# A change to a kernel

A Trainium2 kernel in Tile for eight cores. Each change is traced through the code before it is run; then its result is given, and at the end why.

## The inputs

From the reference program:

~~~python
kernel_name = 'mk_xattn_ffn_d1_seqx_r4_da4cec'
~~~

The reference program's inputs, by name, type and shape, before any split over the cores:

~~~text
x: bfloat16 [16, 100, 256]
ctx_1024: bfloat16 [16, 361, 256]
L0_xattn_Wq: bfloat16 [256, 256]
L0_xattn_bq: bfloat16 [256]
L0_xattn_Wk: bfloat16 [256, 256]
L0_xattn_bk: bfloat16 [256]
L0_xattn_Wv: bfloat16 [256, 256]
L0_xattn_bv: bfloat16 [256]
L0_xattn_Wo: bfloat16 [256, 256]
L0_xattn_bo: bfloat16 [256]
L0_ffn_gate_w: bfloat16 [32, 256]
L0_ffn_gate_bias: bfloat16 [32]
L0_ffn_w_gate: bfloat16 [32, 128, 256]
L0_ffn_w_up: bfloat16 [32, 128, 256]
L0_ffn_w_down: bfloat16 [32, 256, 128]
L0_ffn_sh_gate: bfloat16 [256, 256]
L0_ffn_sh_up: bfloat16 [256, 256]
L0_ffn_sh_down: bfloat16 [256, 256]
~~~

## The kernel

This version passes the check below. Lines that stand in the diff are not repeated here, as marked.

~~~python
import concourse.bass as bass
import concourse.tile as tile
from concourse import mybir
from concourse.libnrt import get_dma_mask_from_physical, logical_to_physical_core_id
F32 = mybir.dt.float32
BF = mybir.dt.bfloat16
FH = mybir.dt.float16
ACT = mybir.ActivationFunctionType
# ... lines 9 to 14 stand in the diff
def input_shard_spec():
    eight = ("core_a", "core_b", "hbm")
    return {
        "x": (eight, None, None),
        "ctx_1024": (eight, None, None),
        "L0_ffn_w_gate": (eight, None, None),
        "L0_ffn_w_up": (eight, None, None),
        "L0_ffn_w_down": (eight, None, None),
    }
def kernel(tc, ins, outs):
    nc = tc.nc
    out = outs[0]
    V, S, G, PE, SP = nc.vector, nc.scalar, nc.gpsimd, nc.tensor, nc.sync
    with tc.tile_pool(name="cst", bufs=1) as cst, \
            tc.tile_pool(name="wk", bufs=2) as wk, \
# ... lines 30 to 91 stand in the diff
        for j in range(4):
            V.memset(one[32 * j:32 * j + 16, 0:1], 1.0)
# ... lines 94 to 139 stand in the diff
                    PE.matmul(ps[:, 200 * m:200 * m + 200], wkk[:, c, 128 * m:128 * m + 128], ctT[:, c, :],
                              start=c == 0, stop=c == 1)
            for p in range(2):
# ... lines 143 to 160 stand in the diff
                    PE.matmul(ps[:, T * m:T * m + T], wq[:, c, 128 * m:128 * m + 128], xnT[b][:, c, :],
                              start=c == 0, stop=c == 1)
            for p in range(2):
# ... lines 164 to 379 stand in the diff
            V.tensor_tensor(out=ob[b][:].rearrange("t (h c) -> t c h", c=2),
# ... lines 381 to 409 stand in the diff
~~~

## The check

Each version is built for the chip and then run in the instruction-level simulator with its race detector on. The run must end, and the outputs must be finite and agree with the reference within bounds. A version can fail by a data race, a semaphore race, a deadlock, NaN or inf, wrong values, a read of memory that it has not written, or a refusal by the build. The simulator fills memory that was never written with NaN and refuses most reads of bytes that still belong to an earlier tile. Tile gives a tile its slot at its first write; tiles of one tag take their slots in the order in which the code first writes them, while other ready work may be reordered; a deadlock over slots is found when the kernel is built.

## Change 1, to the kernel above

~~~diff
--- before.py
+++ after.py
@@ -9,6 +9,7 @@
 ALU = mybir.AluOpType
 AX = mybir.AxisListType
 ALL = [list(range(8))]
+ENG = mybir.EngineType
 NEG = -1e30
 T = 100
 NE = 4
@@ -30,62 +31,55 @@
             tc.tile_pool(name="ex", bufs=9) as exp_, \
             tc.tile_pool(name="psA", bufs=4, space=bass.MemoryType.PSUM) as psA, \
             tc.tile_pool(name="psB", bufs=2, space=bass.MemoryType.PSUM) as psB, \
-            tc.tile_pool(name="psY", bufs=2, space=bass.MemoryType.PSUM) as psY:
+            tc.tile_pool(name="psY", bufs=2, space=bass.MemoryType.PSUM) as psY, \
+            tc.manual_schedule(engines={ENG.PE, ENG.DVE, ENG.Activation, ENG.Pool, ENG.SP}):
         def bank(pool, dt=F32):
             return pool.tile([128, 512 if dt == F32 else 1024], dt, name="bank")
-        xt = cst.tile([T, 2, 256], BF, name="xt")
-        SP.dma_start(out=xt[:], in_=ins["x"][:, :, :].rearrange("b t d -> t b d"))
-        cx = cst.tile([T, 2, 256], BF, name="cx")
-        S.dma_start(out=cx[:], in_=ins["ctx_1024"][:, 0:T, :].rearrange("b t d -> t b d"))
-        def square(name, eng, src, rows="(c p) n -> p c n"):
-            t = cst.tile([128, 2, 256], BF, name=name)
-            eng.dma_start(out=t[:], in_=ins[src][:, :].rearrange(rows, **({"p": 128} if "p) n" in rows else {})))
+        steps = []
+        def at(t, fn, *args):
+            steps.append((t, len(steps), fn, args))
+        def load(eng, name, shape, src):
+            t = cst.tile(shape, BF, name=name)
+            eng.dma_start(out=t[:], in_=src)
             return t
-        wkk = square("wkk", SP, "L0_xattn_Wk")
-        wng = cst.tile([128, NE, 256], BF, name="wng")
-        S.dma_start(out=wng[:], in_=ins["L0_ffn_w_gate"][:, :, :].rearrange("e i h -> i e h"))
-        wq = square("wq", SP, "L0_xattn_Wq")
-        wnu = cst.tile([128, NE, 256], BF, name="wnu")
-        S.dma_start(out=wnu[:], in_=ins["L0_ffn_w_up"][:, :, :].rearrange("e i h -> i e h"))
-        wnd = cst.tile([128, NE, 2, 128], BF, name="wnd")
-        SP.dma_start(out=wnd[:], in_=ins["L0_ffn_w_down"][:, :, :].rearrange("e (p c) i -> p e c i", c=2))
+        W = {n: ins["L0_" + n] for n in ("xattn_Wq", "xattn_Wk", "xattn_Wv", "xattn_Wo", "xattn_bq", "xattn_bk",
+                                         "xattn_bv", "xattn_bo", "ffn_gate_w", "ffn_gate_bias", "ffn_w_gate",
+                                         "ffn_w_up", "ffn_w_down", "ffn_sh_gate", "ffn_sh_up", "ffn_sh_down")}
         bqk = cst.tile([128, 2, 2], BF, name="bqk")
-        SP.dma_start(out=bqk[:, :, 0], in_=ins["L0_xattn_bq"][:].rearrange("(c p) -> p c", p=128))
-        SP.dma_start(out=bqk[:, :, 1], in_=ins["L0_xattn_bk"][:].rearrange("(c p) -> p c", p=128))
-        wv = square("wv", SP, "L0_xattn_Wv")
-        bvb = cst.tile([T, 256], BF, name="bvb")
-        SP.dma_start(out=bvb[:], in_=ins["L0_xattn_bv"][:].unsqueeze(0).to_broadcast([T, 256]))
-        wo = square("wo", SP, "L0_xattn_Wo")
-        bob = cst.tile([T, 256], BF, name="bob")
-        SP.dma_start(out=bob[:], in_=ins["L0_xattn_bo"][:].unsqueeze(0).to_broadcast([T, 256]))
-        gwn = cst.tile([32, 256], BF, name="gwn")
-        SP.dma_start(out=gwn[:], in_=ins["L0_ffn_gate_w"][:, :])
-        gbb = cst.tile([T, 32], BF, name="gbb")
-        SP.dma_start(out=gbb[:], in_=ins["L0_ffn_gate_bias"][:].unsqueeze(0).to_broadcast([T, 32]))
-        sng = cst.tile([128, 2, 256], BF, name="sng")
-        SP.dma_start(out=sng[:], in_=ins["L0_ffn_sh_gate"][:, :].rearrange("(s i) h -> i s h", i=128))
-        snu = cst.tile([128, 2, 256], BF, name="snu")
-        SP.dma_start(out=snu[:], in_=ins["L0_ffn_sh_up"][:, :].rearrange("(s i) h -> i s h", i=128))
-        snd = cst.tile([128, 2, 256], BF, name="snd")
-        SP.dma_start(out=snd[:], in_=ins["L0_ffn_sh_down"][:, :].rearrange("(p c) i -> p c i", c=2))
+        xt = load(SP, "xt", [T, 2, 256], ins["x"][:, :, :].rearrange("b t d -> t b d"))
+        cx = load(S, "cx", [T, 2, 256], ins["ctx_1024"][:, 0:T, :].rearrange("b t d -> t b d"))
+        wkk = load(SP, "wkk", [128, 2, 256], W["xattn_Wk"][:, :].rearrange("(c p) n -> p c n", p=128))
+        wng = load(S, "wng", [128, NE, 256], W["ffn_w_gate"][:, :, :].rearrange("e i h -> i e h"))
+        G.dma_start(out=bqk[:, :, 0], in_=W["xattn_bq"][:].rearrange("(c p) -> p c", p=128))
+        G.dma_start(out=bqk[:, :, 1], in_=W["xattn_bk"][:].rearrange("(c p) -> p c", p=128))
+        wnu = load(SP, "wnu", [128, NE, 256], W["ffn_w_up"][:, :, :].rearrange("e i h -> i e h"))
+        wnd = load(SP, "wnd", [128, NE, 2, 128], W["ffn_w_down"][:, :, :].rearrange("e (p c) i -> p e c i", c=2))
+        wq = load(SP, "wq", [128, 2, 256], W["xattn_Wq"][:, :].rearrange("(c p) n -> p c n", p=128))
+        wv = load(SP, "wv", [128, 2, 256], W["xattn_Wv"][:, :].rearrange("(c p) n -> p c n", p=128))
+        bvb = load(SP, "bvb", [T, 256], W["xattn_bv"][:].unsqueeze(0).to_broadcast([T, 256]))
+        wo = load(SP, "wo", [128, 2, 256], W["xattn_Wo"][:, :].rearrange("(c p) n -> p c n", p=128))
+        bob = load(SP, "bob", [T, 256], W["xattn_bo"][:].unsqueeze(0).to_broadcast([T, 256]))
+        gwn = load(SP, "gwn", [32, 256], W["ffn_gate_w"][:, :])
+        gbb = load(SP, "gbb", [T, 32], W["ffn_gate_bias"][:].unsqueeze(0).to_broadcast([T, 32]))
+        sng = load(SP, "sng", [128, 2, 256], W["ffn_sh_gate"][:, :].rearrange("(s i) h -> i s h", i=128))
+        snu = load(SP, "snu", [128, 2, 256], W["ffn_sh_up"][:, :].rearrange("(s i) h -> i s h", i=128))
+        snd = load(SP, "snd", [128, 2, 256], W["ffn_sh_down"][:, :].rearrange("(p c) i -> p c i", c=2))
         idf = cst.tile([128, 128], F32, name="idf")
         V.memset(idf[:], 0.0)
-        half = cst.tile([T, 2], F32, name="half")
-        V.memset(half[:], -0.5)
         mkq = cst.tile([T, T], BF, name="mkq")
         V.memset(mkq[:], 0.0)
         mkk = cst.tile([T, T], BF, name="mkk")
         V.memset(mkk[:], 0.0)
+        half = cst.tile([T, 2], F32, name="half")
+        V.memset(half[:], -0.5)
+        warm = cst.tile([T, 2], F32, name="warm")
+        S.activation(out=warm[:], in_=half[:], func=ACT.Exp)
         G.affine_select(out=idf[:], in_=idf[:], compare_op=ALU.not_equal, fill=1.0, base=0,
                         pattern=[[-1, 128]], channel_multiplier=1)
         G.affine_select(out=mkq[:], in_=mkq[:], compare_op=ALU.is_ge, fill=NEG, base=0,
                         pattern=[[-1, T]], channel_multiplier=1)
         G.affine_select(out=mkk[:], in_=mkk[:], compare_op=ALU.is_ge, fill=NEG, base=0,
                         pattern=[[1, T]], channel_multiplier=-1)
-        idb = cst.tile([128, 128], BF, name="idb")
-        V.tensor_copy(out=idb[:], in_=idf[:])
-        idh = cst.tile([128, 128], FH, name="idh")
-        V.tensor_copy(out=idh[:], in_=idf[:])
         one = cst.tile([128, 2], F32, name="one")
         V.memset(one[:, 0:1], 0.0)
         V.memset(one[:, 1:2], 1.0)
@@ -94,46 +88,56 @@
             V.memset(one[32 * j:32 * j + 16, 1:2], 0.0)
         oneq = cst.tile([128, 2], F32, name="oneq")
         V.tensor_scalar(out=oneq[:], in0=one[:], scalar1=0.25, scalar2=None, op0=ALU.mult)
-        va = cst.tile([T, 2, 16, 17], FH, name="va")
-        V.memset(va[:, :, :, 16:17], 1.0)
         mst = [cst.tile([T, 2, 272], FH, name=f"mst{b}") for b in range(2)]
         cmb = [cst.tile([T, 128], FH, name=f"cmb{b}") for b in range(2)]
         gsp = [cst.tile([T, 12], F32, name=f"gsp{b}") for b in range(2)]
         tog = [cst.tile([T, 8], F32, name=f"tog{b}") for b in range(2)]
-        for b in range(2):
-            V.memset(mst[b][:], 0.0)
-            V.memset(cmb[b][:], 0.0)
-            V.memset(gsp[b][:], -1e30)
+        V.memset(mst[0][:], 0.0)
+        idb = cst.tile([128, 128], BF, name="idb")
+        V.tensor_copy(out=idb[:], in_=idf[:])
+        idh = cst.tile([128, 128], FH, name="idh")
+        V.tensor_copy(out=idh[:], in_=idf[:])
+        va = cst.tile([T, 2, 16, 17], FH, name="va")
         bkf = cst.tile([128, 2, 2], F32, name="bkf")
         bqp = cst.tile([128, 2, 2], F32, name="bqp")
-        def normalise(dst, src):
+        def more_constants():
+            G.memset(va[:, :, :, 16:17], 1.0)
+            G.memset(mst[1][:], 0.0)
+            for b in range(2):
+                G.memset(cmb[b][:], 0.0)
+                G.memset(gsp[b][:], -1e30)
+        def biases():
+            for p in range(2):
+                G.tensor_scalar(out=bkf[:, :, p], in0=bqk[:, :, 1], scalar1=1.0, scalar2=one[:, p:p + 1],
+                                op0=ALU.add, op1=ALU.mult)
+            G.tensor_scalar(out=bkf[:], in0=bkf[:], scalar1=-1.0, scalar2=None, op0=ALU.add)
+            for p in range(2):
+                G.tensor_scalar(out=bqp[:, :, p], in0=bqk[:, :, 0], scalar1=oneq[:, p:p + 1], scalar2=None,
+                                op0=ALU.mult)
+        def normalise(t, dst, src):
             st = wk.tile([T, 6], F32, name="st")
-            V.bn_stats(out=st[:], in_=src)
             mv = wk.tile([T, 2], F32, name="mv")
-            V.bn_aggr(out=mv[:], in_=st[:])
             ve = wk.tile([T, 1], F32, name="ve")
-            V.tensor_scalar(out=ve[:], in0=mv[:, 1:2], scalar1=1e-5, scalar2=None, op0=ALU.add)
             rs = wk.tile([T, 1], F32, name="rs")
-            G.tensor_tensor(out=rs[:], in0=ve[:], in1=half[:, 0:1], op=ALU.pow)
-            V.tensor_scalar(out=dst, in0=src, scalar1=mv[:, 0:1], scalar2=rs[:], op0=ALU.subtract, op1=ALU.mult)
+            at(t, lambda: V.bn_stats(out=st[:], in_=src))
+            at(t + .40, lambda: V.bn_aggr(out=mv[:], in_=st[:]))
+            at(t + .54, lambda: V.tensor_scalar(out=ve[:], in0=mv[:, 1:2], scalar1=1e-5, scalar2=None, op0=ALU.add))
+            at(t + .75, lambda: G.tensor_tensor(out=rs[:], in0=ve[:], in1=half[:, 0:1], op=ALU.pow))
+            at(t + 1.40, lambda: V.tensor_scalar(out=dst, in0=src, scalar1=mv[:, 0:1], scalar2=rs[:],
+                                                 op0=ALU.subtract, op1=ALU.mult))
         xn = cst.tile([T, 2, 256], FH, name="xn")
         xnT = [cst.tile([128, 2, T], FH, name=f"xnT{b}") for b in range(2)]
         qq = [cst.tile([128, 2, 2, T], FH, name=f"qq{b}") for b in range(2)]
         kk = [cst.tile([128, 2, 2, T], FH, name=f"kk{p}") for p in range(2)]
         ctT = cst.tile([128, 2, 200], BF, name="ctT")
-        def keys():
-            for p in range(2):
-                G.tensor_scalar(out=bkf[:, :, p], in0=bqk[:, :, 1], scalar1=1.0, scalar2=one[:, p:p + 1],
-                                op0=ALU.add, op1=ALU.mult)
-                G.tensor_scalar(out=bqp[:, :, p], in0=bqk[:, :, 0], scalar1=oneq[:, p:p + 1], scalar2=None,
-                                op0=ALU.mult)
-            G.tensor_scalar(out=bkf[:], in0=bkf[:], scalar1=-1.0, scalar2=None, op0=ALU.add)
+        def ctx_transposed():
             ps = bank(psB, BF)
             for c in range(2):
                 for b in range(2):
                     PE.transpose(out=ps[:, c * 200 + b * T:c * 200 + (b + 1) * T],
                                  in_=cx[:, b, 128 * c:128 * c + 128], identity=idb[0:T, 0:T])
             S.copy(out=ctT[:].rearrange("p c t -> p (c t)"), in_=ps[:, 0:400])
+        def keys():
             ps = bank(psB)
             for m in range(2):
                 for c in range(2):
@@ -143,18 +147,19 @@
                 for m in range(2):
                     src = ps[:, 200 * m:200 * m + 200]
                     dst = kk[p][:, m].rearrange("p b k -> p (b k)")
-                    if m == 0:
+                    if p == 0:
                         V.tensor_scalar(out=dst, in0=src, scalar1=one[:, p:p + 1], scalar2=bkf[:, m, p:p + 1],
                                         op0=ALU.mult, op1=ALU.add)
                     else:
                         S.activation(out=dst, in_=src, func=ACT.Identity, scale=one[:, p:p + 1],
                                      bias=bkf[:, m, p:p + 1])
-        def queries(b):
+        def x_transposed(b):
             ps = bank(psB, FH)
             for c in range(2):
                 PE.transpose(out=ps[:, T * c:T * c + T], in_=xn[:, b, 128 * c:128 * c + 128],
                              identity=idh[0:T, 0:T])
             V.tensor_copy(out=xnT[b][:].rearrange("p c t -> p (c t)"), in_=ps[:, 0:200])
+        def queries(b):
             ps = bank(psB)
             for m in range(2):
                 for c in range(2):
@@ -164,216 +169,253 @@
                 for m in range(2):
                     src = ps[:, T * m:T * m + T]
                     dst = qq[b][:, p, m, :]
-                    if m == 0:
+                    if p == 0:
                         V.tensor_scalar(out=dst, in0=src, scalar1=oneq[:, p:p + 1], scalar2=bqp[:, m, p:p + 1],
                                         op0=ALU.mult, op1=ALU.add)
                     else:
                         S.activation(out=dst, in_=src, func=ACT.Identity, scale=oneq[:, p:p + 1],
                                      bias=bqp[:, m, p:p + 1])
-        mine = [cst.tile([128, 2, 768], BF, name=f"mine{k}") for k in range(2)]
-        wall = [cst.tile([128, 8, 1536], BF, name=f"wall{k}") for k in range(2)]
+        mine = [cst.tile([128, 768], BF, name=f"mine{k}") for k in range(NE)]
+        wall = [cst.tile([128, 8, 768], BF, name=f"wall{k}") for k in range(NE)]
         wsh = cst.tile([128, 2, 768], BF, name="wsh")
-        def transpose6(dst, g, u, d, eng):
-            ps = bank(psY, BF)
-            for n, src in enumerate((g[:, 0:128], g[:, 128:256], u[:, 0:128], u[:, 128:256], d[0], d[1])):
-                PE.transpose(out=ps[:, 128 * n:128 * n + 128], in_=src, identity=idb[:])
-            if eng is S:
-                S.copy(out=dst, in_=ps[:, 0:768])
-            else:
-                V.tensor_copy(out=dst, in_=ps[:, 0:768])
         every = [cst.tile([T, 7, 256], BF, name=f"every{b}") for b in range(2)]
         ob = [cst.tile([T, 256], BF, name=f"ob{b}") for b in range(2)]
-        def send_weights(cc):
-            for k in range(2):
-                for n in range(2):
-                    e = 2 * k + n
-                    transpose6(mine[k][:, n, :], wng[:, e, :], wnu[:, e, :],
-                               (wnd[:, e, 0, :], wnd[:, e, 1, :]), S if n == 0 else V)
-                cc.remote_dma_broadcast_einops(wall[k][:], mine[k][:].rearrange("p n w -> p (n w)"),
-                                               remote_sem=cc.sems[k], repeat="R p f -> S p R f")
-            for k in range(2):
-                cc.wait_inc(cc.sems[k], 16, acquire=[wall[k][:]])
+        def transpose6(t, dst, g, u, d, eng, gap=(0, 0, 0)):
+            box = []
+            def pair(n, two):
+                if not box:
+                    box.append(bank(psY, BF))
+                for i, src in enumerate(two):
+                    PE.transpose(out=box[0][:, 256 * n + 128 * i:256 * n + 128 * i + 128], in_=src, identity=idb[:])
+            def copy():
+                if eng is S:
+                    S.copy(out=dst, in_=box[0][:, 0:768])
+                else:
+                    V.tensor_copy(out=dst, in_=box[0][:, 0:768])
+            at(t + gap[0], pair, 0, (g[:, 0:128], g[:, 128:256]))
+            at(t + gap[1], pair, 1, (u[:, 0:128], u[:, 128:256]))
+            at(t + gap[2], pair, 2, d)
+            at(t + gap[2] + .45, copy)
+        def send(k):
+            cc.remote_dma_broadcast_einops(wall[k][:], mine[k][:], remote_sem=cc.sems[k], repeat="R p f -> S p R f")
         x1 = cst.tile([T, 2, 256], F32, name="x1")
         h32 = cst.tile([T, 2, 256], F32, name="h32")
         hT = cst.tile([128, 2, 2, T], FH, name="hT")
         hTf = cst.tile([128, 2, 2, T], F32, name="hTf")
         xb = cst.tile([T, 2, 256], F32, name="xb")
+        gwT = cst.tile([128, 2, 32], F32, name="gwT")
+        cT = [cst.tile([128, T], FH, name=f"cT{b}") for b in range(2)]
         mq4 = mkq[:].unsqueeze(1).to_broadcast([T, 4, T])
         mk4 = mkk[:].unsqueeze(1).to_broadcast([T, 4, T])
-        def attend(b):
-            for j in range(4):
-                ps = bank(psA)
-                pv = ps[0:T, 0:400].rearrange("q (p c k) -> q p c k", p=2, c=2)
-                PE.matmul(ps[0:T, 0:400].rearrange("q (s k) -> q s k", s=4), idb[0:T, 0:T], mq4,
+        def attend(b, t1, t2, t3):
+            ps1 = [None] * 4
+            ps2 = [None] * 4
+            q2 = wk.tile([128, 2, 2, T], FH, name="q2")
+            pt = wk.tile([T, 4, 400], FH, name="pt")
+            def view(ps):
+                return ps[0:T, 0:400].rearrange("q (p c k) -> q p c k", p=2, c=2)
+            def masks(ps, j, m4):
+                ps[j] = bank(psA)
+                PE.matmul(ps[j][0:T, 0:400].rearrange("q (s k) -> q s k", s=4), idb[0:T, 0:T], m4,
                           start=True, stop=False)
-                r = slice(32 * j, 32 * j + 32)
+            def scores1(p, c):
+                for j in range(4):
+                    r = slice(32 * j, 32 * j + 32)
+                    PE.matmul(view(ps1[j])[:, p, c, :], qq[b][r, p, c, :], kk[p][r, c, b, :],
+                              start=False, stop=p == 1 and c == 1)
+            def rowmax(j):
+                V.tensor_reduce(
+                    out=mst[b][:, :, 0:256].rearrange("q p (c x) -> q p c x", c=2)[:, :, :, 32 * j + 16],
+                    in_=view(ps1[j]), axis=AX.X, op=ALU.max)
+            def maxT():
+                pm = bank(psB)
                 for p in range(2):
                     for c in range(2):
-                        PE.matmul(pv[:, p, c, :], qq[b][r, p, c, :], kk[p][r, c, b, :],
-                                  start=False, stop=p == 1 and c == 1)
-                V.tensor_reduce(
-                    out=mst[b][:, :, 0:256].rearrange("q p (c x) -> q p c x", c=2)[:, :, :, 32 * j + 16],
-                    in_=pv, axis=AX.X, op=ALU.max)
-            if b == 0:
-                project_v()
-            pm = bank(psB)
+                        s = 2 * p + c
+                        PE.matmul(pm[:, T * s:T * s + T],
+                                  mst[b][:, p, 16 * p + 128 * c:16 * p + 128 * c + 128],
+                                  idh[0:T, 0:T], start=True, stop=True)
+                V.tensor_tensor(out=q2[:].rearrange("x p c q -> x (p c q)"),
+                                in0=qq[b][:].rearrange("x p c q -> x (p c q)"), in1=pm[:, 0:400], op=ALU.add)
+            def scores2(p, c):
+                for j in range(4):
+                    r = slice(32 * j, 32 * j + 32)
+                    PE.matmul(view(ps2[j])[:, p, c, :], kk[p][r, c, b, :], q2[r, p, c, :],
+                              start=False, stop=p == 1 and c == 1)
+            def expo(j):
+                S.activation(out=pt[:, j, :], in_=ps2[j][0:T, 0:400], func=ACT.Exp)
+            for j in range(4):
+                at(t1 + .2 * j, masks, ps1, j, mq4)
+                at(t1 + 1.3 + .48 * j, rowmax, j)
+                at(t2 - .9 + .3 * j, masks, ps2, j, mk4)
+                at(t2 + 1.0 + .39 * j, expo, j)
             for p in range(2):
                 for c in range(2):
-                    s = 2 * p + c
-                    PE.matmul(pm[:, T * s:T * s + T], mst[b][:, p, 16 * p + 128 * c:16 * p + 128 * c + 128],
-                              idh[0:T, 0:T], start=True, stop=True)
-            q2 = wk.tile([128, 2, 2, T], FH, name="q2")
-            V.tensor_tensor(out=q2[:].rearrange("x p c q -> x (p c q)"),
-                            in0=qq[b][:].rearrange("x p c q -> x (p c q)"), in1=pm[:, 0:400], op=ALU.add)
-            pt = wk.tile([T, 4, 400], FH, name="pt")
-            for j in range(4):
-                ps = bank(psA)
-                pv = ps[0:T, 0:400].rearrange("q (p c k) -> q p c k", p=2, c=2)
-                PE.matmul(ps[0:T, 0:400].rearrange("q (s k) -> q s k", s=4), idb[0:T, 0:T], mk4,
-                          start=True, stop=False)
-                r = slice(32 * j, 32 * j + 32)
-                for p in range(2):
-                    for c in range(2):
-                        PE.matmul(pv[:, p, c, :], kk[p][r, c, b, :], q2[r, p, c, :],
-                                  start=False, stop=p == 1 and c == 1)
-                S.activation(out=pt[:, j, :], in_=ps[0:T, 0:400], func=ACT.Exp)
-            po = bank(psB)
-            pv = po[0:T, 0:272].rearrange("q (h d) -> q h d", d=17)
-            for j in range(4):
+                    at(t1 + .9 + .05 * (2 * p + c), scores1, p, c)
+                    at(t2 + .75 + .05 * (2 * p + c), scores2, p, c)
+            at(t2, maxT)
+            box = {}
+            rz = wk.tile([T, 16], F32, name="rz")
+            on = wk.tile([T, 256], FH, name="on")
+            oT = wk.tile([128, 2, T], FH, name="oT")
+            def values(j):
+                if j == 0:
+                    box["po"] = bank(psB)
                 for p in range(2):
                     for c in range(2):
                         s, h = 2 * p + c, 8 * c + 2 * j + p
-                        PE.matmul(pv[:, h, :], pt[:, j, T * s:T * s + T], va[:, b, h, :], start=True, stop=True)
-            rz = wk.tile([T, 16], F32, name="rz")
-            V.reciprocal(out=rz[:], in_=pv[:, :, 16])
-            on = wk.tile([T, 256], FH, name="on")
-            V.tensor_tensor(out=on[:].rearrange("q (h d) -> q h d", d=16), in0=pv[:, :, 0:16],
-                            in1=rz[:].unsqueeze(2).to_broadcast([T, 16, 16]), op=ALU.mult)
-            pt_ = bank(psB, FH)
+                        PE.matmul(box["po"][0:T, 17 * h:17 * h + 17], pt[:, j, T * s:T * s + T], va[:, b, h, :],
+                                  start=True, stop=True)
+            def norm_o():
+                pv = box["po"][0:T, 0:272].rearrange("q (h d) -> q h d", d=17)
+                V.reciprocal(out=rz[:], in_=pv[:, :, 16])
+                V.tensor_tensor(out=on[:].rearrange("q (h d) -> q h d", d=16), in0=pv[:, :, 0:16],
+                                in1=rz[:].unsqueeze(2).to_broadcast([T, 16, 16]), op=ALU.mult)
+            def oTs():
+                ps = bank(psB, FH)
+                for c in range(2):
+                    PE.transpose(out=ps[:, T * c:T * c + T], in_=on[:, 128 * c:128 * c + 128],
+                                 identity=idh[0:T, 0:T])
+                V.tensor_copy(out=oT[:].rearrange("p c t -> p (c t)"), in_=ps[:, 0:200])
+            def project_o():
+                pw = bank(psB)
+                for c in range(2):
+                    PE.matmul(pw[0:T, 0:256], oT[:, c, :], wo[:, c, :], start=c == 0, stop=c == 1)
+                V.tensor_tensor(out=x1[:, b, :], in0=pw[0:T, 0:256], in1=xb[:, b, :], op=ALU.add)
+            def hTs():
+                ps = bank(psB)
+                for c in range(2):
+                    PE.transpose(out=ps[:, T * c:T * c + T], in_=h32[:, b, 128 * c:128 * c + 128],
+                                 identity=idf[0:T, 0:T])
+                S.copy(out=hT[:, b].rearrange("x c t -> x (c t)"), in_=ps[:, 0:200])
+                V.tensor_copy(out=hTf[:, b].rearrange("x c t -> x (c t)"), in_=ps[:, 0:200])
+            for j in range(4):
+                at(t2 + 1.5 + .39 * j, values, j)
+            at(t3, norm_o)
+            at(t3 + .75, oTs)
+            at(t3 + 1.2, project_o)
+            normalise(t3 + 1.9, h32[:, b, :], x1[:, b, :])
+            at(t3 + 3.7, hTs)
+            route(b, t3 + 4.4)
+        def project_v(b):
+            G.tensor_tensor(out=xb[:, b, :], in0=xt[:, b, :], in1=bob[:], op=ALU.add)
+            ps = bank(psB)
             for c in range(2):
-                PE.transpose(out=pt_[:, T * c:T * c + T], in_=on[:, 128 * c:128 * c + 128], identity=idh[0:T, 0:T])
-            oT = wk.tile([128, 2, T], FH, name="oT")
-            V.tensor_copy(out=oT[:].rearrange("p c t -> p (c t)"), in_=pt_[:, 0:200])
-            pw = bank(psB)
-            for c in range(2):
-                PE.matmul(pw[0:T, 0:256], oT[:, c, :], wo[:, c, :], start=c == 0, stop=c == 1)
-            V.tensor_tensor(out=x1[:, b, :], in0=pw[0:T, 0:256], in1=xb[:, b, :], op=ALU.add)
-            normalise(h32[:, b, :], x1[:, b, :])
-            ph = bank(psB)
-            for c in range(2):
-                PE.transpose(out=ph[:, T * c:T * c + T], in_=h32[:, b, 128 * c:128 * c + 128],
-                             identity=idf[0:T, 0:T])
-            S.copy(out=hT[:, b].rearrange("x c t -> x (c t)"), in_=ph[:, 0:200])
-            V.tensor_copy(out=hTf[:, b].rearrange("x c t -> x (c t)"), in_=ph[:, 0:200])
-        def project_v():
-            for b in range(2):
-                G.tensor_tensor(out=xb[:, b, :], in0=xt[:, b, :], in1=bob[:], op=ALU.add)
-                ps = bank(psB)
-                for c in range(2):
-                    PE.matmul(ps[0:T, 0:256], ctT[:, c, T * b:T * b + T], wv[:, c, :], start=c == 0, stop=c == 1)
-                V.tensor_tensor(out=va[:, b, :, 0:16], in0=ps[0:T, 0:256].rearrange("k (h d) -> k h d", d=16),
-                                in1=bvb[:].rearrange("k (h d) -> k h d", d=16), op=ALU.add)
-            for s in range(2):
-                transpose6(wsh[:, s, :], sng[:, s, :], snu[:, s, :],
-                           (snd[:, 0, 128 * s:128 * s + 128], snd[:, 1, 128 * s:128 * s + 128]), S if s == 0 else V)
+                PE.matmul(ps[0:T, 0:256], ctT[:, c, T * b:T * b + T], wv[:, c, :], start=c == 0, stop=c == 1)
+            V.tensor_tensor(out=va[:, b, :, 0:16], in0=ps[0:T, 0:256].rearrange("k (h d) -> k h d", d=16),
+                            in1=bvb[:].rearrange("k (h d) -> k h d", d=16), op=ALU.add)
+        def gate_transposed():
             ps = bank(psB, BF)
             for c in range(2):
                 PE.transpose(out=ps[:, 32 * c:32 * c + 32], in_=gwn[:, 128 * c:128 * c + 128],
                              identity=idb[0:32, 0:32])
             V.tensor_copy(out=gwT[:].rearrange("p c e -> p (c e)"), in_=ps[:, 0:64])
-        gwT = cst.tile([128, 2, 32], F32, name="gwT")
-        cT = [cst.tile([128, T], FH, name=f"cT{b}") for b in range(2)]
-        def route(b):
-            pl = bank(psB)
-            for c in range(2):
-                PE.matmul(pl[0:T, 0:32], hTf[:, b, c, :], gwT[:, c, :], start=c == 0, stop=c == 1)
+        def route(b, t):
             ex = wk.tile([T, 32], F32, name="ex")
-            S.activation(out=ex[:], in_=pl[0:T, 0:32], func=ACT.Exp, scale=-1.0)
-            V.tensor_scalar(out=ex[:], in0=ex[:], scalar1=1.0, scalar2=None, op0=ALU.add)
             sc = wk.tile([T, 32], F32, name="sc")
-            V.reciprocal(out=sc[:], in_=ex[:])
             sb = wk.tile([T, 32], F32, name="sb")
-            V.tensor_tensor(out=sb[:], in0=sc[:], in1=gbb[:], op=ALU.add)
             q4 = sb[:].rearrange("t (g m) -> t g m", m=4)
             hl = wk.tile([T, 2, 8, 2], F32, name="hl")
-            V.tensor_tensor(out=hl[:, 0], in0=q4[:, :, 0:2], in1=q4[:, :, 2:4], op=ALU.max)
-            V.tensor_tensor(out=hl[:, 1], in0=q4[:, :, 0:2], in1=q4[:, :, 2:4], op=ALU.min)
             m1 = wk.tile([T, 2, 8], F32, name="m1")
             m2 = wk.tile([T, 8], F32, name="m2")
-            V.tensor_tensor(out=m1[:], in0=hl[:, :, :, 0], in1=hl[:, :, :, 1], op=ALU.max)
-            V.tensor_tensor(out=m2[:], in0=hl[:, 0, :, 0], in1=hl[:, 0, :, 1], op=ALU.min)
-            V.tensor_tensor(out=m2[:], in0=m2[:], in1=m1[:, 1], op=ALU.max)
-            V.tensor_tensor(out=gsp[b][:, 0:8], in0=m1[:, 0], in1=m2[:], op=ALU.add)
-            V.max(out=tog[b][:], in_=gsp[b][:, 0:8])
-            V.memset(tog[b][:, 4:8], -1e30)
             gm = wk.tile([T, 12], F32, name="gm")
-            V.match_replace(out=gm[:], in_to_replace=tog[b][:], in_values=gsp[b][:], imm_value=-2e30)
             ma = wk.tile([T, 32], F32, name="ma")
-            V.scalar_tensor_tensor(out=ma[:].rearrange("t (g m) -> t g m", m=4),
-                                   in0=gm[:, 0:8].unsqueeze(2).to_broadcast([T, 8, 4]), scalar=-1e29,
-                                   in1=q4, op0=ALU.is_le, op1=ALU.mult)
             toe = wk.tile([T, 8], F32, name="toe")
-            V.max(out=toe[:], in_=ma[:])
             mr = wk.tile([T, 32], F32, name="mr")
-            V.match_replace(out=mr[:], in_to_replace=toe[:], in_values=ma[:], imm_value=-1e30)
             w = wk.tile([T, 32], F32, name="w")
             wsum = wk.tile([T, 1], F32, name="wsum")
-            V.scalar_tensor_tensor(out=w[:], in0=mr[:], scalar=-1e29, in1=sc[:],
-                                   op0=ALU.is_le, op1=ALU.mult, accum_out=wsum[:])
-            V.tensor_scalar(out=wsum[:], in0=wsum[:], scalar1=1e-20, scalar2=None, op0=ALU.add)
-            V.reciprocal(out=wsum[:], in_=wsum[:])
-            V.tensor_scalar(out=cmb[b][:, 0:32], in0=w[:], scalar1=wsum[:], scalar2=1.25,
-                            op0=ALU.mult, op1=ALU.mult)
-            ps = bank(psB, FH)
-            PE.transpose(out=ps[:, 0:T], in_=cmb[b][:], identity=idh[0:T, 0:T])
-            V.tensor_copy(out=cT[b][:], in_=ps[:, 0:T])
-        def quad(b, yy, es, wts, first, last):
-            n4 = len(wts)
-            nt = n4 * T
+            def logits():
+                pl = bank(psB)
+                for c in range(2):
+                    PE.matmul(pl[0:T, 0:32], hTf[:, b, c, :], gwT[:, c, :], start=c == 0, stop=c == 1)
+                S.activation(out=ex[:], in_=pl[0:T, 0:32], func=ACT.Exp, scale=-1.0)
+            def transposed():
+                ps = bank(psB, FH)
+                PE.transpose(out=ps[:, 0:T], in_=cmb[b][:], identity=idh[0:T, 0:T])
+                V.tensor_copy(out=cT[b][:], in_=ps[:, 0:T])
+            at(t, logits)
+            chain = (
+                lambda: V.tensor_scalar(out=ex[:], in0=ex[:], scalar1=1.0, scalar2=None, op0=ALU.add),
+                lambda: V.reciprocal(out=sc[:], in_=ex[:]),
+                lambda: V.tensor_tensor(out=sb[:], in0=sc[:], in1=gbb[:], op=ALU.add),
+                lambda: V.tensor_tensor(out=hl[:, 0], in0=q4[:, :, 0:2], in1=q4[:, :, 2:4], op=ALU.max),
+                lambda: V.tensor_tensor(out=hl[:, 1], in0=q4[:, :, 0:2], in1=q4[:, :, 2:4], op=ALU.min),
+                lambda: V.tensor_tensor(out=m1[:], in0=hl[:, :, :, 0], in1=hl[:, :, :, 1], op=ALU.max),
+                lambda: V.tensor_tensor(out=m2[:], in0=hl[:, 0, :, 0], in1=hl[:, 0, :, 1], op=ALU.min),
+                lambda: V.tensor_tensor(out=m2[:], in0=m2[:], in1=m1[:, 1], op=ALU.max),
+                lambda: V.tensor_tensor(out=gsp[b][:, 0:8], in0=m1[:, 0], in1=m2[:], op=ALU.add),
+                lambda: V.max(out=tog[b][:], in_=gsp[b][:, 0:8]),
+                lambda: V.memset(tog[b][:, 4:8], -1e30),
+                lambda: V.match_replace(out=gm[:], in_to_replace=tog[b][:], in_values=gsp[b][:], imm_value=-2e30),
+                lambda: V.scalar_tensor_tensor(out=ma[:].rearrange("t (g m) -> t g m", m=4),
+                                               in0=gm[:, 0:8].unsqueeze(2).to_broadcast([T, 8, 4]), scalar=-1e29,
+                                               in1=q4, op0=ALU.is_le, op1=ALU.mult),
+                lambda: V.max(out=toe[:], in_=ma[:]),
+                lambda: V.match_replace(out=mr[:], in_to_replace=toe[:], in_values=ma[:], imm_value=-1e30),
+                lambda: V.scalar_tensor_tensor(out=w[:], in0=mr[:], scalar=-1e29, in1=sc[:],
+                                               op0=ALU.is_le, op1=ALU.mult, accum_out=wsum[:]),
+                lambda: V.tensor_scalar(out=wsum[:], in0=wsum[:], scalar1=1e-20, scalar2=None, op0=ALU.add),
+                lambda: V.reciprocal(out=wsum[:], in_=wsum[:]),
+                lambda: V.tensor_scalar(out=cmb[b][:, 0:32], in0=w[:], scalar1=wsum[:], scalar2=1.25,
+                                        op0=ALU.mult, op1=ALU.mult),
+            )
+            for i, fn in enumerate(chain):
+                at(t + .75 + .22 * i, fn)
+            at(t + .8 + .22 * len(chain), transposed)
+        yy = [None, None]
+        a1s = {}
+        def weights(n):
+            if n == 0:
+                return None, [wsh[:, s, :] for s in range(2)]
+            k, m = divmod(n - 1, 2)
+            rs = range(4 * m, 4 * m + 4)
+            return [4 * r + k for r in rs], [wall[k][:, r, :] for r in rs]
+        def up(b, n):
+            es, wts = weights(n)
+            nt = len(wts) * T
             pg = bank(psA)
             pu = bank(psA)
-            for n, w_ in enumerate(wts):
-                for o, ps in ((0, pg), (256, pu)):
+            for o, ps in ((0, pg), (256, pu)):
+                for i, w_ in enumerate(wts):
                     for c in range(2):
-                        PE.matmul(ps[:, T * n:T * n + T], w_[:, o + 128 * c:o + 128 * c + 128], hT[:, b, c, :],
+                        PE.matmul(ps[:, T * i:T * i + T], w_[:, o + 128 * c:o + 128 * c + 128], hT[:, b, c, :],
                                   start=c == 0, stop=c == 1)
             th = exp_.tile([128, 400], FH, name="th")
             S.activation(out=th[:, 0:nt], in_=pg[:, 0:nt], func=ACT.Tanh, scale=0.5)
+            us = exp_.tile([128, 400], FH, name="us")
+            S.mul(out=us[:, 0:nt], in_=pu[:, 0:nt], mul=0.5 if es is None else 1.0)
             gs = exp_.tile([128, 400], FH, name="gs")
             V.scalar_tensor_tensor(out=gs[:, 0:nt], in0=th[:, 0:nt], scalar=1.0, in1=pg[:, 0:nt],
                                    op0=ALU.add, op1=ALU.mult)
-            us = exp_.tile([128, 400], FH, name="us")
+            a1 = exp_.tile([128, 400], FH, name="a1")
+            V.tensor_tensor(out=a1[:, 0:nt], in0=gs[:, 0:nt], in1=us[:, 0:nt], op=ALU.mult)
+            a1s[b, n] = a1
+        def scale(b, n):
+            es, wts = weights(n)
+            if es is None:
+                return
+            pc = bank(psB)
+            for i, e in enumerate(es):
+                PE.matmul(pc[:, T * i:T * i + T], idh[:, e:e + 1].to_broadcast([128, 128]), cT[b][:],
+                          start=True, stop=True)
+            cs = exp_.tile([128, 400], FH, name="cs")
+            S.copy(out=cs[:], in_=pc[:, 0:400])
             act = exp_.tile([128, 400], FH, name="act")
-            if es is None:
-                S.mul(out=us[:, 0:nt], in_=pu[:, 0:nt], mul=0.5)
-                V.tensor_tensor(out=act[:, 0:nt], in0=gs[:, 0:nt], in1=us[:, 0:nt], op=ALU.mult)
-            else:
-                S.copy(out=us[:, 0:nt], in_=pu[:, 0:nt])
-                a1 = exp_.tile([128, 400], FH, name="a1")
-                V.tensor_tensor(out=a1[:], in0=gs[:], in1=us[:], op=ALU.mult)
-                pc = bank(psB)
-                for n, e in enumerate(es):
-                    PE.matmul(pc[:, T * n:T * n + T], idh[:, e:e + 1].to_broadcast([128, 128]), cT[b][:],
-                              start=True, stop=True)
-                cs = exp_.tile([128, 400], FH, name="cs")
-                S.copy(out=cs[:], in_=pc[:, 0:400])
-                V.tensor_tensor(out=act[:], in0=a1[:], in1=cs[:], op=ALU.mult)
-            for n, w_ in enumerate(wts):
-                for c in range(2):
-                    PE.matmul(yy[:, T * c:T * c + T], w_[:, 512 + 128 * c:512 + 128 * c + 128],
-                              act[:, T * n:T * n + T], start=first and n == 0 and c == 0,
-                              stop=last and n == n4 - 1 and c == 1)
-        def experts(b):
-            yy = bank(psY)
-            quad(b, yy, None, [wsh[:, s, :] for s in range(2)], True, False)
-            for k in range(2):
-                for m in range(4):
-                    rs = (2 * m, 2 * m + 1)
-                    quad(b, yy, [4 * r + 2 * k + n for r in rs for n in range(2)],
-                         [wall[k][:, r, 768 * n:768 * n + 768] for r in rs for n in range(2)],
-                         False, k == 1 and m == 3)
+            V.tensor_tensor(out=act[:], in0=a1s[b, n][:], in1=cs[:], op=ALU.mult)
+            a1s[b, n] = act
+        def down(b, n):
+            es, wts = weights(n)
+            if n == 0:
+                yy[b] = bank(psY)
+            act = a1s[b, n]
+            for i, w_ in enumerate(wts):
+                for c in range(2):
+                    PE.matmul(yy[b][:, T * c:T * c + T], w_[:, 512 + 128 * c:512 + 128 * c + 128],
+                              act[:, T * i:T * i + T], start=n == 0 and i == 0 and c == 0,
+                              stop=n == 8 and i == 3 and c == 1)
+        def finish(b):
             yT = wk.tile([128, 2, T], FH, name="yT")
-            V.tensor_copy(out=yT[:].rearrange("p c t -> p (c t)"), in_=yy[:, 0:200])
+            V.tensor_copy(out=yT[:].rearrange("p c t -> p (c t)"), in_=yy[b][:, 0:200])
             ps = bank(psB, FH)
             for c in range(2):
                 PE.transpose(out=ps[0:T, 128 * c:128 * c + 128], in_=yT[:, c, :], identity=idh[:])
@@ -381,29 +423,60 @@
                             in0=ps[0:T, 0:256].rearrange("t (c h) -> t c h", c=2),
                             in1=x1[:, b, :].rearrange("t (h c) -> t c h", c=2), op=ALU.add)
         ov = out[:, :, :].rearrange("(r b) t h -> t r b h", r=8)
-        def gather(cc, b):
+        def gather(b):
             for arm in tc.SwitchCoreId([mybir.EngineType.Pool, mybir.EngineType.SP], n=128):
                 rank = arm.logical % 8
                 phys = [logical_to_physical_core_id(arm.logical - rank + r) for r in range(8)]
                 mask = [get_dma_mask_from_physical(phys[r], phys[0]) for r in range(8)]
                 if rank:
-                    cc.remote_dma(every[b][:, rank - 1, :], ob[b][:], remote_sem=cc.sems[2 + b],
+                    cc.remote_dma(every[b][:, rank - 1, :], ob[b][:], remote_sem=cc.sems[NE + b],
                                   pid=phys[0] % 8, routing_id=arm.pa.rid, dma_engine_mask=mask[rank])
                 else:
                     SP.dma_start(out=ov[:, 0, b, :], in_=ob[b][:])
-                    cc.wait_inc(cc.sems[2 + b], sum(bin(m).count("1") for m in mask[1:]), acquire=[every[b][:]])
+                    cc.wait_inc(cc.sems[NE + b], sum(bin(m).count("1") for m in mask[1:]), acquire=[every[b][:]])
                     SP.dma_start(out=ov[:, 1:8, b, :], in_=every[b][:])
-        with tc.collective(replica_groups=ALL, shared_outs=[w[:] for w in wall + every], sems=4) as cc:
-            send_weights(cc)
-            normalise(xn[:, 0, :], xt[:, 0, :])
-            keys()
-            queries(0)
-            normalise(xn[:, 1, :], xt[:, 1, :])
-            queries(1)
-            attend(0)
-            route(0)
-            attend(1)
-            route(1)
-            for b in range(2):
-                experts(b)
-                gather(cc, b)
+        normalise(10.9, xn[:, 0, :], xt[:, 0, :])
+        normalise(11.25, xn[:, 1, :], xt[:, 1, :])
+        at(11.5, ctx_transposed)
+        at(11.0, biases)
+        at(12.5, more_constants)
+        at(12.7, x_transposed, 0)
+        at(12.9, keys)
+        for k in range(NE):
+            transpose6(13.0, mine[k][:], wng[:, k, :], wnu[:, k, :], (wnd[:, k, 0, :], wnd[:, k, 1, :]),
+                       S if k % 2 == 0 else V,
+                       ((0, .95, 1.9), (.1, 1.0, 2.2), (2.6, 2.7, 2.8), (3.2, 3.3, 3.4))[k])
+            at(15.5 + .4 * k, send, k)
+        at(13.8, queries, 0)
+        at(13.9, x_transposed, 1)
+        at(15.3, queries, 1)
+        at(16.45, project_v, 0)
+        at(20.9, project_v, 1)
+        for s in range(2):
+            transpose6(19.0 + .7 * s, wsh[:, s, :], sng[:, s, :], snu[:, s, :],
+                       (snd[:, 0, 128 * s:128 * s + 128], snd[:, 1, 128 * s:128 * s + 128]), S if s == 0 else V)
+        at(21.3, gate_transposed)
+        attend(0, 14.3, 17.3, 20.2)
+        attend(1, 18.1, 21.4, 24.4)
+        seq = [(up, 0, 0), (up, 0, 1), (up, 0, 2), (up, 0, 3), (up, 0, 4), (down, 0, 0), (up, 1, 0), (down, 1, 0)]
+        for n in range(1, 5):
+            seq += [(scale, 0, n), (up, 1, n), (down, 0, n)]
+        for n in range(1, 5):
+            seq += [(scale, 1, n), (up, 0, n + 4), (down, 1, n)]
+        for n in range(5, 9):
+            seq += [(scale, 0, n), (up, 1, n), (down, 0, n)]
+        seq += [(finish, 0), (gather, 0), (scale, 1, 5), (scale, 1, 6)]
+        for n in range(5, 9):
+            seq += [(down, 1, n)] + ([(scale, 1, n + 2)] if n < 7 else [])
+        seq += [(finish, 1), (gather, 1)]
+        cost = {up: .82, scale: .2, down: .41, finish: .2, gather: 0}
+        t = 24.0
+        for fn, *args in seq:
+            at(t, fn, *args)
+            t += cost[fn]
+        with tc.collective(replica_groups=ALL, shared_outs=[w[:] for w in wall + every], sems=NE + 2) as cc:
+            for k, (_, _, fn, args) in enumerate(sorted(steps, key=lambda s: s[:2])):
+                fn(*args)
+                if fn is send and args[0] == NE - 1:
+                    for k in range(NE):
+                        cc.wait_inc(cc.sems[k], 16, acquire=[wall[k][:]])
~~~

### Trace

1. The diff in order, without judgement.
- `ENG` is new, and `tc.manual_schedule(engines={PE, DVE, Activation, Pool, SP})` is opened. Work is queued by `at(t, fn, *args)` into `steps`, then emitted in sorted order of time and queue index.
- Loads go through `load`. `warm` is new, and some memsets move to Pool.
- `normalise`, the keys, queries and transposes are split into timed steps.
- `mine` and `wall` become four tiles each, one per expert, with six semaphores. `transpose6` is split into three `pair` calls and a `copy`, using psY banks.
- `attend` is split over psA (4 slots) and psB (2 slots), `route` becomes a timed chain, and experts become `up`, `scale`, `down`, `finish`.
- `gather` uses `cc.sems[NE + b]`. A final loop emits everything and adds the waits after `send(3)`.

2. Constants and loads. `more_constants` calls `G.memset` on `va`, `mst[1]`, `cmb` and `gsp`, all SBUF tiles, so Pool may write them. `biases` runs on Pool at 11.0 with SBUF operands; its `bqk` loads are traced earlier. `warm` reads `half` after its memset. `mst[0]` is filled on DVE before any step, and `mst[1]` at 12.5, ahead of its rowmax at 19.4. Nothing is unwritten here.

3. Front of the sequence. `normalise(10.9, …)` ends at 12.3 and `x_transposed(0)` is at 12.7. The second ends at 12.65 and its transpose is at 13.9. `ctx_transposed` at 11.5 precedes `keys` at 12.9. `queries(0)` at 13.8 and `queries(1)` at 15.3 follow their `xnT`. First scores are at 14.3 + .9 = 15.2, after `qq[0]` and `kk`. These producers precede their readers.

4. Is the psY rotation in order? First writes of the four weight tiles are at 13.0, 13.1, 15.6 and 16.2. Copies are at `t + gap[2] + .45`: k=0 at 15.35, k=1 at 15.65, k=2 at 16.25, k=3 at 16.85. With two slots, k=2 can take the one that k=0 releases (15.35 before 15.6) and k=3 the one that k=1 releases (15.65 before 16.2). The shared weights begin at 19.0. The rotation closes.

5. Does each `send(k)` follow the copy that fills its source? The send reads `mine[k][:]`, and `mine[k]` is written only by `copy` with `dst = mine[k][:]`. Send times are `15.5 + .4 * k`.
- k=0: copy 15.35, send 15.5.
- k=1: copy 15.65, send 15.9.
- k=2: copy 13.0 + 2.8 + .45 = 16.25, send 16.3.
- k=3: copy 13.0 + 3.4 + .45 = 16.85, send 15.5 + 1.2 = 16.7.

The last pair is inverted by .15, far more than float rounding. `sorted(steps, key=lambda s: s[:2])` therefore calls `send(3)` before the V copy into `mine[3]`. No memset or other line writes `mine[3]`. Dependencies follow traced order, so the copy becomes a write after the send's read; nothing makes the send wait for the copy. The broadcast reads a tile with no writer yet, and since a slot comes at first write, the tile has no slot at that read.

6. The receiving side. The loop calls `wait_inc(cc.sems[k], 16, acquire=[wall[k][:]])` after `send(3)`, once for each of four sems. Gathers use indices 4 and 5, within `sems=NE + 2` = 6. The inner `k` shadows the loop variable, but the outer `enumerate` resets it and it is not used otherwise. The semaphore indices close; they do not repair the data read in step 5.

7. psA in `attend(0, 14.3, 17.3, 20.2)`: rowmax at 15.6, 16.08, 16.56, 17.04. Second masks at 16.4, 16.7, 17.0, 17.3. Each second mask follows the rowmax that frees its slot, so the change from `ps1` to `ps2` closes.

8. psA across batches: do `attend(1)` first masks find a free slot? They are at 18.1, 18.3, 18.5, 18.7. The four slots hold the `ps2` tiles of batch 0, whose last two `scores2` are at 18.15 and 18.2 and whose `expo` calls start at 18.3. The mask at 18.1 therefore stands on PE before further PE writes into the bank that must be released for it. If `manual_schedule` holds PE to traced order, as its name says, PE waits at the mask for work queued behind it: a cycle over slots. This is a second fault, later in traced order than step 5.

9. Later attention and routing. Batch 1 rowmax at 19.4, 19.88, 20.36, 20.84 precedes second masks at 20.5, 20.8, 21.1, 21.4. `project_v(1)` at 20.9 precedes `values` from 22.9. `hTs` for batch 0 at 23.9 precedes `up` at 24.0; for batch 1 at 28.1, `up(1, 0)` is at 28.51. `cT[0]` is made at 29.58, and `scale(0, 1)` is at about 29.74. `cT[1]` is made at 33.78 and first used near 35.46. All close.

10. Accumulation. `down` writes `yy[b]` with `start` only at n=0, i=0, c=0. The Trainium skill's PSUM page says the first matmul clears the written bits of the whole bank, so the first later write to the other columns overwrites. Each batch has its own psY bank. This closes.

11. Weighing. Step 5 rests on arithmetic and holds on every schedule: `send(3)` is traced at 16.7 and the only writer of `mine[3]` at 16.85. It is met while tracing, or as a read of unwritten bytes. The cycle of step 8 depends on ordering after tracing and comes later in the sequence; it is the main rival if the read is not refused when traced. The forecast is a read of never-written memory.

Verdict before the run: it reads memory that it has not written, or goes out of bounds (chance of passing: 3 in 100).

### Result

The version deadlocked.

~~~text
concourse.bass_interp.DeadlockException: Deadlock detected!
Tile bank_436 (needed by I-437, InstMatmult from kernel.py::219) is waiting for a slot of tag 'bank' (without tag= or offset=, a tile's tag is its name) of pool 'psA' (bufs=4); all of that tag's slots are held by bank_401, bank_414, bank_417, bank_420.
If the tiles on a line above must be live at the same time, raise bufs= for their tag or give some of them another tag.
Core 0, ins I-438, InstMatmult from kernel.py::243 deadlocked waiting for instruction I-437, InstMatmult from kernel.py::219 to start in instruction I-438
Core 0, ins I-439, InstMatmult from kernel.py::243 deadlocked waiting for instruction I-438, InstMatmult from kernel.py::243 to start in instruction I-439
Core 0, ins I-440, InstMatmult from kernel.py::243 deadlocked waiting for instruction I-439, InstMatmult from kernel.py::243 to start in instruction I-440
Core 0, ins I-444, InstMatmult from kernel.py::243 deadlocked waiting for instruction I-443, InstMatmult from kernels/tile_own_b
~~~

## Trying a fix

Step 8 found this: `bank_436` is batch 1's first mask tile (I-437, line 219), the four holders are batch 0's `ps2`, and I-438 to I-440 (line 243) are `scores2`. The message is cut. Masks must follow each `expo`; step 5's `send(3)` must follow its copy.

~~~diff
--- before.py
+++ after.py
@@ -447,5 +447,5 @@
                        S if k % 2 == 0 else V,
                        ((0, .95, 1.9), (.1, 1.0, 2.2), (2.6, 2.7, 2.8), (3.2, 3.3, 3.4))[k])
-            at(15.5 + .4 * k, send, k)
+            at(15.5 + .5 * k, send, k)
         at(13.8, queries, 0)
         at(13.9, x_transposed, 1)
@@ -458,5 +458,5 @@
         at(21.3, gate_transposed)
         attend(0, 14.3, 17.3, 20.2)
-        attend(1, 18.1, 21.4, 24.4)
+        attend(1, 18.9, 21.7, 24.4)
         seq = [(up, 0, 0), (up, 0, 1), (up, 0, 2), (up, 0, 3), (up, 0, 4), (down, 0, 0), (up, 1, 0), (down, 1, 0)]
         for n in range(1, 5):
~~~

Masks at 18.9, 19.1, 19.3, 19.5 follow `expo` at 18.3, 18.69, 19.08, 19.47. Second masks at 20.8 to 21.7 each follow their rowmax, the last at 21.64; `values` ends at 24.37, before `norm_o` at 24.4. `send(3)` at 17.0 follows 16.85. Both PSUM pools psB and psY close. The risk is a hidden fault in the gathers or their switch under the manual schedule. Chance of passing: 77 in 100.

The patched version passed the check.

The run confirms that the two time edits together pass the check; it was not run on a chip. This is a cure: PE no longer waits ahead of `scores2`. The send edit was not tested alone. "Masks must follow each `expo`" is too strong: a mask need only come, in PE's order, after every PE instruction that its slot's release depends on, directly or through another engine's queue. For the last mask that is more than `scores2`: Activation runs the `S.copy` for `wsh` at 19.45 before `expo(3)` at 19.47, and that copy needs the PE transposes of 19.0. The patch moves batch 1's first masks, scores and rowmax later by .8, and the work timed from `t2` later by .3. Moving the masks alone to the patched times would not do, because `scores1` would still stand at 19.0, before the masks at 19.1, 19.3 and 19.5.

## Why change 1 failed

The rule comes from the message: each later PE matmul waits for the previous one "to start", so PE keeps the written order. A first write to a full pool then closes a cycle when the slot's release needs PE work written behind it. In the original kernel each mask, its scores and its reader stood together per `j`, so no mask preceded the scores of a held bank.

On a chip. The build stops while the instructions are being ordered, so no program exists and nothing reaches a chip.

The trace in hindsight. Step 8 found the cycle, then left it conditional ("If `manual_schedule` holds PE to traced order") and ranked it second. Step 11 went wrong: it put step 5 first as "met while tracing". The section on the check says that a deadlock over slots is found when the kernel is built, so the printed text already put the cycle ahead of a simulator read. A refusal at tracing is contradicted by the result: `send(3)` is written at 16.7, before the mask at 18.1, yet the build went on to the ordering of that mask.

Step 5's arithmetic is right: copy at 16.85, send at 16.7. What that inversion alone would have reported is not run, and its claim about a missing slot is unproved. The patched version does not have it: `at(15.5 + .5 * k, send, k)` puts the sends at 15.5, 16.0, 16.5 and 17.0, each after its copy.

The deciding times of steps 5 and 8 recount correctly.

To carry over. When a hand-set order fixes one engine's queue, check for each first write to a full pool that every instruction on that same engine that the slot's release depends on, directly or through the other engines' queues, is written earlier. Rank a slot cycle that the build finds ahead of a fault only the simulator would see.
